# A change to a kernel

A Trainium2 kernel in Tile for eight cores. Each change is traced through the code before it is run; then its result is given, and at the end why.

## The inputs

From the reference program:

~~~python
kernel_name = 'mk_macaron_d1_jaxref_r8_6e2d94'
~~~

The reference program's inputs, by name, type and shape, before any split over the cores:

~~~text
L0_attn_x: bfloat16 [1, 2048, 128]
L0_attn_norm1_w: bfloat16 [128]
L0_attn_norm1_b: bfloat16 [128]
L0_attn_norm2_w: bfloat16 [128]
L0_attn_norm2_b: bfloat16 [128]
L0_attn_wq: bfloat16 [128, 128]
L0_attn_wk: bfloat16 [128, 128]
L0_attn_wv: bfloat16 [128, 128]
L0_attn_wo: bfloat16 [128, 128]
L0_attn_w1: bfloat16 [512, 128]
L0_attn_b1: bfloat16 [512]
L0_attn_w2: bfloat16 [128, 512]
L0_attn_b2: bfloat16 [128]
L0_attn_ls1: bfloat16 [128]
L0_attn_ls2: bfloat16 [128]
L0_ffn_Wr: bfloat16 [128, 8]
L0_ffn_Wu: bfloat16 [7, 128, 512]
L0_ffn_Wg: bfloat16 [7, 128, 512]
L0_ffn_Wd: bfloat16 [7, 512, 128]
L0_ffn_Wu_s: bfloat16 [128, 512]
L0_ffn_Wg_s: bfloat16 [128, 512]
L0_ffn_Wd_s: bfloat16 [512, 128]
~~~

## The kernel

This version passes the check below.

~~~python
import numpy as np
import concourse.bass as bass
import concourse.tile as tile
from concourse import mybir
from concourse.kernels.custom_comms.mesh import tile_mesh_allgather_device
F = mybir.dt.float32
B = mybir.dt.bfloat16
H = mybir.dt.float16
I32 = mybir.dt.int32
ACT = mybir.ActivationFunctionType
OP = mybir.AluOpType
AX = mybir.AxisListType
EPS = 1e-5
WINDOW = 125
CAP = 64
NS = 7 * CAP
RT8 = float(np.sqrt(8.0))
def input_shard_spec():
    return {"L0_attn_x": (None, ("core_a", "core_b", "hbm"), None)}
def _consts():
    import ml_dtypes
    i = np.arange(128)
    ident = np.eye(128)
    ustrict = (i[:, None] < i[None, :]).astype(np.float64)
    rm = np.zeros((128, 128))
    for e in range(128):
        j = e % 8
        if j < 4:
            rm[e + 4, e] = -1.0
        else:
            rm[e - 4, e] = 1.0
    own = ((i[None, :] - i[:, None] >= 0) & (i[None, :] - i[:, None] < WINDOW)).astype(np.float64)
    prev = ((i[None, :] + 128 - i[:, None]) < WINDOW).astype(np.float64)
    hd = i // 8
    before = (hd // 4) * 4 + (hd % 4 + 3) % 4
    bdrot = (hd[:, None] == before[None, :]).astype(np.float64)
    c1 = np.concatenate([ident, ustrict], 1).astype(ml_dtypes.bfloat16)
    c2 = np.concatenate([rm, own, prev, bdrot], 1).astype(ml_dtypes.bfloat16)
    qm = ((i[:, None] % 32) // 8 == np.arange(4)[None, :]).astype(np.float64)
    even = (qm[:, 0] + qm[:, 2])[:, None]
    c0, n0 = 75.0 * RT8 / 8.0, -1.02 / 8.0
    odd = 1.0 - even
    cf = np.concatenate([i[:, None], qm, even, odd, c0 * even, c0 * odd, n0 * even, n0 * odd, 0 * even + 1e-12], 1).astype(np.float32)
    inv = 1.0 / 10000.0 ** (np.arange(0, 8, 2) / 8.0)
    tab = np.zeros((8, 128, 642), np.float64)
    tabh = np.zeros((8, 128, 256), np.float64)
    for c in range(8):
        t = np.arange(256) + c * 256
        f = t[None, :] * inv[i % 4][:, None]
        fh = (t[None, 0:128] - 128) * inv[i % 4][:, None]
        tabh[c] = np.concatenate([np.cos(fh), np.sin(fh)], 1)
        tab[c, :, 0:256] = np.cos(f)
        tab[c, :, 256:512] = np.sin(f)
        tab[c, :, 512:640] = prev * (1.0 if c > 0 else 0.0)
        tab[c, :, 640:642] = 1.0 if c > 0 else 0.0
    return c1, c2, cf, tab.astype(np.float16), tabh.astype(np.float16)
class K:
    pass
def rsqrt(k, out, v, eps):
    k.nc.vector.tensor_scalar(out, v, eps, None, OP.add)
    k.nc.gpsimd.tensor_tensor(out, out, k.mhalf[:, 0:out.shape[1]], OP.pow)
def early_stats(k, src):
    nc = k.nc
    nc.vector.bn_stats(k.st[:, 1, :], src)
    nc.vector.bn_aggr(k.mv[:, 1, :], k.st[:, 1, :])
    rsqrt(k, k.r[:, 1:2], k.mv[:, 1, 1:2], EPS)
class Warm:
    def __init__(self, k):
        self.k, self.t = k, k.pp.tile([128, 512], F, name="warm", tag="a")
    def __call__(self, n):
        for _ in range(n):
            self.k.nc.tensor.matmul(self.t[:, 0:128], lhsT=self.k.ones[:], rhs=self.k.ones[:], start=True, stop=True)
class Acc:
    def __init__(self, nc):
        self.nc, self.start = nc, True
    def __call__(self, out, lhsT, rhs, stop=False):
        self.nc.tensor.matmul(out, lhsT=lhsT, rhs=rhs, start=self.start, stop=stop, skip_group_check=True)
        self.start = False
def moe(k, src, last, hooks, warm):
    nc, tc, wp, pp, dp = k.nc, k.tc, k.wp, k.pp, k.dp
    sfx = "_m2" if last else "_m1"
    def hook(n):
        if n in hooks:
            hooks[n]()
    st, mv, r = k.st, k.mv, k.r
    z = dp.tile([128, 2, 128], B, name="z" + sfx)
    m = dp.tile([128, 2], F, name="m" + sfx)
    mb = m[:].unsqueeze(2).broadcast_to([128, 2, 8])
    oh = dp.tile([128, 2, 8], B, name="oh" + sfx)
    def stats(b):
        nc.vector.bn_stats(st[:, b, :], src[:, b, :])
        nc.vector.bn_aggr(mv[:, b, :], st[:, b, :])
    def onehot():
        nc.vector.reduce_max(m[:], L[:], axis=AX.X)
        nc.vector.tensor_tensor(oh[:], L[:], mb, OP.is_ge)
    def zn(b):
        nc.vector.tensor_scalar(z[:, b, :], k.x2p[b] if last else src[:, b, :], mv[:, b, 0:1], r[:, b:b + 1], OP.subtract, OP.mult)
    def zt(b):
        nc.tensor.transpose(zp[:, b * 128:(b + 1) * 128], z[:, b, :], k.ident)
    zp = pp.tile([128, 256], B, name="zp", tag="b")
    R = pp.tile([128, 2, 8], F, name="R", tag="b")
    nc.tensor.matmul(R[:], lhsT=k.ones[0:1, :], rhs=k.base[0:1, 0:2, :], start=True, stop=False)
    if last:
        L = k.L
        onehot()
        zn(1)
        nc.vector.bn_stats(st[:, 0, :], k.x2p[0])
    else:
        tp = pp.tile([128, 256], B, name="tpb", tag="b")
        xT = dp.tile([128, 256], B, name="xTb")
        for b in range(2):
            nc.tensor.transpose(tp[:, b * 128:(b + 1) * 128], src[:, b, :], k.ident)
        warm(4)
        stats(0)
        stats(1)
        rsqrt(k, r[:], mv[:, :, 1], EPS)
        hook("router")
        nc.vector.tensor_copy(xT[:], tp[:])
        L = pp.tile([128, 2, 8], F, name="L", tag="b")
        for b in range(2):
            nc.tensor.matmul(L[:, b, :], lhsT=xT[:, b * 128:(b + 1) * 128], rhs=k.Wr_hi[:], start=True, stop=False)
            nc.tensor.matmul(L[:, b, :], lhsT=xT[:, b * 128:(b + 1) * 128], rhs=k.Wr_lo[:], start=False, stop=True)
        warm(3)
        onehot()
    nc.tensor.matmul(R[:], lhsT=k.ustrict, rhs=oh[:], start=False, stop=False)
    nc.tensor.matmul(R[:, 1, :], lhsT=k.ones[:], rhs=oh[:, 0, :], start=False, stop=True)
    warm(11 if last else 3)
    sl = dp.tile([128, 2, 8], F, name="sl" + sfx)
    slot = dp.tile([128, 2], F, name="slot" + sfx)
    ta = dp.tile([128, 2, 8], F, name="ta" + sfx)
    tb = dp.tile([128, 2, 8], F, name="tb" + sfx)
    P = dp.tile([128, 2, NS], B, name="P" + sfx)
    slot_h = dp.tile([128, 2], H, name="sloth" + sfx)
    zT = dp.tile([128, 256], B, name="zT" + sfx)
    srow = pp.tile([128, 256], F, name="srow", tag="b")
    xg = [pp.tile([128, w], F, name="xg", tag="b") for w in (4 * CAP, 3 * CAP)]
    xs = dp.tile([128, NS], B, name="xs" + sfx)
    def pm(lo, hi):
        for b in range(2):
            nc.vector.tensor_scalar(P[:, b, lo:hi], k.iota_h[:, lo:hi], slot[:, b:b + 1], None, OP.is_equal)
    def gather(i):
        lo, hi = ((0, 4 * CAP), (4 * CAP, NS))[i]
        for b in range(2):
            nc.tensor.matmul(xg[i][:], lhsT=z[:, b, :], rhs=P[:, b, lo:hi], start=(b == 0), stop=(b == 1))
    if last:
        nc.vector.tensor_tensor(sl[:], oh[:], R[:], OP.mult)
        nc.vector.bn_aggr(mv[:, 0, :], st[:, 0, :])
        nc.vector.tensor_reduce(slot[:], sl[:], axis=AX.X, op=OP.add)
        rsqrt(k, r[:, 0:1], mv[:, 0, 1:2], EPS)
        nc.vector.tensor_tensor(ta[:], mb, L[:], OP.subtract)
        zt(1)
        warm(4)
        pm(0, 4 * CAP)
        zn(0)
        zt(0)
    else:
        zn(0)
        zt(0)
        nc.vector.tensor_tensor(sl[:], oh[:], R[:], OP.mult)
        zn(1)
        zt(1)
        warm(4)
        nc.vector.tensor_reduce(slot[:], sl[:], axis=AX.X, op=OP.add)
        nc.vector.tensor_tensor(ta[:], mb, L[:], OP.subtract)
        pm(0, 4 * CAP)
    nc.scalar.copy(zT[:], zp[:])
    gather(0)
    pm(4 * CAP, NS)
    gather(1)
    nc.vector.tensor_copy(slot_h[:], slot[:])
    nc.gpsimd.tensor_tensor(ta[:], ta[:], r[:].unsqueeze(2).broadcast_to([128, 2, 8]), OP.mult)
    nc.scalar.copy(xs[:, 0:4 * CAP], xg[0][:])
    if last:
        for b in range(2):
            nc.scalar.copy(src[:, b, :], k.x2p[b])
    nc.scalar.activation(tb[:], ta[:], ACT.Tanh, scale=0.5)
    nc.vector.tensor_copy(xs[:, 4 * CAP:], xg[1][:])
    hs = dp.tile([128, 4, 256], B, name="hs" + sfx)
    tiles = {}
    def shA(cc):
        ag, au = tiles["s", cc] = [pp.tile([128, 512], F, name="a", tag="a") for _ in range(2)]
        for a, W in ((ag, k.Wg_s), (au, k.Wu_s)):
            for c in range(2):
                nc.tensor.matmul(a[:, c * 256:(c + 1) * 256], lhsT=W[:, 2 * cc + c::4], rhs=zT[:], start=True, stop=True)
    def shS(cc):
        ag, au = tiles["s", cc]
        s = dp.tile([128, 512], B, name="s" + sfx, tag="s", bufs=3)
        nc.scalar.activation(s[:], ag[:], ACT.Silu)
        nc.vector.scalar_tensor_tensor(hs[:, 2 * cc:2 * cc + 2, :].rearrange("p c t -> p (c t)"), s[:], 0.5, au[:], OP.mult, OP.mult)
    shA(0)
    nc.gpsimd.tensor_scalar(ta[:], tb[:], 1.0, None, OP.add)
    nc.gpsimd.tensor_scalar(tb[:], tb[:], -1.0, 1.0, OP.mult, OP.add)
    nc.vector.reciprocal(ta[:], ta[:])
    nc.gpsimd.tensor_tensor(ta[:], ta[:], tb[:], OP.mult)
    shS(0)
    shA(1)
    for b in range(2):
        nc.tensor.matmul(srow[:, b * 128:(b + 1) * 128], lhsT=slot_h[:, b:b + 1].broadcast_to([128, 128]), rhs=k.ident, start=True, stop=True)
    p = dp.tile([128, 2], F, name="p" + sfx)
    nc.vector.tensor_reduce(p[:], ta[:], axis=AX.X, op=OP.add)
    ph = dp.tile([128, 2], H, name="ph" + sfx)
    with nc.allow_low_precision(reason="weight of a bf16 operand"):
        nc.vector.reciprocal(ph[:], p[:])
    shS(1)
    srow_h = dp.tile([128, 256], H, name="srowh" + sfx)
    nc.scalar.copy(srow_h[:], srow[:])
    PT = dp.tile([128, 4, 256], B, name="PT" + sfx)
    tok = (lambda b: slice(b, None, 2)) if last else (lambda b: slice(b * 128, (b + 1) * 128))
    y = dp.tile([128, 4, 128], B, name="y" + sfx)
    ps = dp.tile([128, 4], F, name="psl" + sfx)
    pq = pp.tile([128, 4], F, name="pq", tag="b")
    yps = [pp.tile([128, 2, 128], F, name="yp", tag="b") for _ in range(2)]
    acc = pp.tile([128, 2, 128], F, name="acc", tag="b")
    add = Acc(nc)
    hts = {}
    NE = (2, 2, 2, 1)
    if last:
        k.oh2 = oh
    else:
        k.oh1 = oh
    def eA(g):
        ag, au = tiles["e", g] = [pp.tile([128, 512], F, name="a", tag="a") for _ in range(2)]
        for a, W in ((ag, k.Wg), (au, k.Wu)):
            for i in range(NE[g]):
                e = 2 * g + i
                for c in range(4):
                    o = (i * 4 + c) * CAP
                    nc.tensor.matmul(a[:, o:o + CAP], lhsT=W[:, e, c::4], rhs=xs[:, e * CAP:(e + 1) * CAP], start=True, stop=True)
    def eS(g):
        (ag, au), w = tiles["e", g], NE[g] * CAP
        s = dp.tile([128, 512], B, name="s" + sfx, tag="s", bufs=3)
        nc.scalar.activation(s[:, 0:4 * w], ag[:, 0:4 * w], ACT.Silu)
        h = hts[g] = dp.tile([128, 512], B, name="h" + sfx, tag="h", bufs=3)
        nc.vector.tensor_tensor(h[:, 0:4 * w], s[:, 0:4 * w], au[:, 0:4 * w], OP.mult)
    def eD(g):
        for i in range(NE[g]):
            for c in range(4):
                o = (i * 4 + c) * CAP
                nc.tensor.matmul(yps[g % 2][i * CAP:(i + 1) * CAP, g // 2, :], lhsT=hts[g][:, o:o + CAP], rhs=k.Wd[:, 2 * g + i, c, :], start=(c == 0), stop=(c == 3))
    def eY(g):
        w = NE[g] * CAP
        nc.scalar.activation(y[0:w, g, :], yps[g % 2][0:w, g // 2, :], ACT.Copy, scale=ps[0:w, g:g + 1])
    def eC(g):
        w = NE[g] * CAP
        for b in range(2):
            add(acc[:, b, :], PT[0:w, g, tok(b)], y[0:w, g, :], stop=(g == 3))
    def ePT(g):
        w = NE[g] * CAP
        eng = nc.gpsimd if g else nc.vector
        eng.tensor_scalar(PT[0:w, g, :], srow_h[0:w, :], float(g * 128), k.iota_p[0:w, 0:1], OP.subtract, OP.is_equal)
    eA(0)
    for gg in range(4):
        for b in range(2):
            ww = min(128, NS - 128 * gg)
            nc.tensor.matmul(pq[0:ww, gg:gg + 1], lhsT=P[:, b, gg * 128:gg * 128 + ww], rhs=ph[:, b:b + 1], start=(b == 0), stop=(b == 1))
    eA(1)
    eS(0)
    nc.vector.tensor_copy(ps[:, 0:3], pq[:, 0:3])
    nc.vector.tensor_copy(ps[0:64, 3:4], pq[0:64, 3:4])
    for g in range(4):
        ePT(g)
    def shD(b):
        for c in range(4):
            add(acc[:, b, :], hs[:, c, tok(b)], k.Wd_s[:, c, :])
    shD(0)
    eS(1)
    eA(2)
    eD(0)
    eS(2)
    eY(0)
    shD(1)
    eA(3)
    eD(1)
    eS(3)
    if last:
        for b in range(2):
            for q in range(2):
                add(acc[64 * q:64 * q + 64, b, :], k.ident_f[:, b::2], src[:, q, :])
    else:
        add(acc[:], k.ident, src[:])
        hook("prep")
    eC(0)
    eY(1)
    eD(2)
    eY(2)
    eC(1)
    eD(3)
    eY(3)
    eC(2)
    if last:
        flags(k)
    eC(3)
    return acc
def flags(k):
    nc, dp = k.nc, k.dp
    cnt = k.pp.tile([128, 48], F, name="cnt", tag="b")
    nc.tensor.matmul(cnt[:], lhsT=k.ones[0:1, :], rhs=k.lim[:], start=True, stop=False)
    for i, oh in enumerate((k.oh1, k.oh2)):
        for b in range(2):
            nc.tensor.matmul(cnt[:, 8 * i:8 * i + 8], lhsT=k.ones[:], rhs=oh[:, b, :], start=False, stop=False)
    nc.tensor.matmul(cnt[:, 16:48], lhsT=k.ones[:], rhs=k.bad, start=False, stop=True)
    fl = dp.tile([128, 2], F, name="fl")
    flb = dp.tile([128, 2], B, name="flb")
    nc.vector.tensor_reduce(fl[:, 0:1], cnt[:, 0:16], axis=AX.X, op=OP.add)
    nc.vector.reduce_max(fl[:, 1:2], cnt[:], axis=AX.X)
    nc.vector.tensor_scalar(flb[:], fl[:, 0:1].broadcast_to([128, 2]), float(512 - 2 * (7 * CAP + 4096)), fl[:, 1:2], OP.subtract, OP.max)
    tile_mesh_allgather_device(k.tc, k.flx[:], flb[:], "R p f -> S p R f", replica_groups=[list(range(8))])
def attention(k, x1, hooks):
    nc, tc, wp, pp, dp = k.nc, k.tc, k.wp, k.pp, k.dp
    warm = Warm(k)
    st = dp.tile([128, 2, 6], F, name="sta")
    mv = dp.tile([128, 2, 2], F, name="mva")
    for b in range(2):
        nc.vector.bn_stats(st[:, b, :], x1[:, b, :])
    for b in range(2):
        nc.vector.bn_aggr(mv[:, b, :], st[:, b, :])
    r1 = dp.tile([128, 2], F, name="r1")
    r12 = dp.tile([128, 2], F, name="r12")
    rsqrt(k, r12[:], mv[:, :, 1], EPS * EPS / (1.0 + EPS))
    rsqrt(k, r1[:], mv[:, :, 1], EPS)
    x1s = dp.tile([128, 2, 128], F, name="x1s")
    nc.vector.tensor_copy(x1s[:], x1[:])
    hooks["weights"]()
    hooks["ffn_w1"]()
    warm(2)
    zh = dp.tile([128, 2, 128], B, name="zh")
    zhp = pp.tile([128, 256], B, name="zhp", tag="b")
    hT = dp.tile([128, 256], B, name="hT")
    for b in range(2):
        nc.vector.tensor_scalar(zh[:, b, :], x1[:, b, :], mv[:, b, 0:1], r12[:, b:b + 1], OP.subtract, OP.mult)
        nc.tensor.transpose(zhp[:, b * 128:(b + 1) * 128], zh[:, b, :], k.ident)
    hooks["ffn_w2"]()
    nc.vector.tensor_scalar(hT[:], zhp[:], k.vec[:, 0:1], k.vec[:, 1:2], OP.mult, OP.add)
    zr = dp.tile([128, 2, 128], F, name="zr")
    raw = pp.tile([128, 2, 256], F, name="raw", tag="b")
    rot = pp.tile([128, 2, 256], F, name="rot", tag="b")
    for t, i in ((rot, 1), (raw, 0)):
        nc.tensor.matmul(t[:, 0, :], lhsT=k.wkT[:, i * 128:i * 128 + 128], rhs=hT[:], start=True, stop=True)
        nc.tensor.matmul(t[:, 1, :], lhsT=k.wqT[:, i * 128:i * 128 + 128], rhs=hT[:], start=True, stop=True)
    vp = pp.tile([128, 2, 128], F, name="vp", tag="b")
    for b in range(2):
        nc.tensor.matmul(vp[:, b, :], lhsT=hT[:, b * 128:(b + 1) * 128], rhs=k.wvT[:], start=True, stop=True)
    hx = k.hx
    sq = dp.tile([128, 2, 256], B, name="sq")
    trot = dp.tile([128, 2, 256], B, name="trot")
    traw = dp.tile([128, 2, 256], B, name="traw")
    kqr = dp.tile([128, 2, 256], B, name="kqr")
    kr, qr = kqr[:, 0, :], kqr[:, 1, :]
    kmx = dp.tile([128, 2], F, name="kmx")
    kq = dp.tile([128, 2], F, name="kq")
    cos = k.tab[:, 0:256].unsqueeze(1).broadcast_to([128, 2, 256])
    sin = k.tab[:, 256:512].unsqueeze(1).broadcast_to([128, 2, 256])
    nc.vector.tensor_tensor(trot[:], rot[:], sin, OP.mult)
    nc.scalar.activation(sq[:], raw[:], ACT.Square)
    nc.vector.tensor_copy(k.hflag[:], k.tab[:, 640:641])
    nc.gpsimd.tensor_scalar(k.qmaskh[:], k.qmask, k.hflag[:, 0:1], None, OP.mult)
    knqn = pp.tile([128, 2, 2, 128], F, name="knqn", tag="b")
    kn, qn = knqn[:, 0], knqn[:, 1]
    nc.tensor.matmul(knqn[:], lhsT=k.bdrot, rhs=sq[:], start=True, stop=True)
    nc.scalar.copy(hx[:, 128:256], vp[:, 1, :])
    warm(8)
    nc.vector.tensor_tensor(traw[:], raw[:], cos, OP.mult)
    nc.vector.reduce_max(kmx[:], kn, axis=AX.X)
    nc.vector.tensor_tensor(qr, traw[:, 1, :], trot[:, 1, :], OP.add)
    nc.vector.tensor_tensor(kq[:, 1:2], kmx[:, 0:1], kmx[:, 1:2], OP.max)
    nc.vector.tensor_tensor(kr, traw[:, 0, :], trot[:, 0, :], OP.add)
    km = dp.tile([128, 4, 3, 128], B, name="km")
    va = dp.tile([128, 3, 16, 9], B, name="va")
    nc.gpsimd.memset(va[:, :, :, 8:9], 1.0)
    qm = dp.tile([128, 2, 2, 128], B, name="qm")
    bnd = dp.tile([128, 2, 128], F, name="bnd")
    def shift_a(qb):
        nc.scalar.activation(bnd[:, qb, :], qn[:, qb, :], ACT.Ln, scale=kq[:, qb:qb + 1], bias=k.tiny[:, 0:1])
        nc.scalar.activation(bnd[:, qb, :], bnd[:, qb, :], ACT.Exp, scale=0.5)
    def shift_b(qb, q, eng):
        eng.tensor_scalar(qm[:, qb, q, :], qr[:, qb * 128:qb * 128 + 128], (k.meven, k.modd)[q], (k.codd, k.ceven)[q], OP.mult, OP.add)
    def shift_c(qb):
        for q, mk in ((0, k.nodd), (1, k.neven)):
            nc.vector.scalar_tensor_tensor(qm[:, qb, q, :], bnd[:, qb, :], mk, qm[:, qb, q, :], OP.mult, OP.add)
    kr2 = kr.rearrange("p (b t) -> p b t", b=2)
    def qmk(j):
        j = j % 4
        return k.qmask[:, j:j + 1]
    shift_a(1)
    shift_b(1, 0, nc.gpsimd)
    shift_b(1, 1, nc.vector)
    nc.vector.tensor_scalar(km[:, 0, 1:3, :], kr2, qmk(0), qmk(1), OP.mult, OP.add)
    nc.scalar.activation(km[:, 2, 1:3, :], kr2, ACT.Identity, bias=qmk(3), scale=qmk(2))
    nc.vector.tensor_scalar(km[:, 1, 1:3, :], kr2, qmk(1), qmk(2), OP.mult, OP.add)
    nc.scalar.activation(km[:, 3, 1:3, :], kr2, ACT.Identity, bias=qmk(0), scale=qmk(3))
    shift_c(1)
    nc.gpsimd.tensor_copy(hx[:, 256:257], kmx[:, 1:2])
    nc.gpsimd.tensor_copy(hx[:, 0:128], kr[:, 128:256])
    nc.vector.tensor_copy(va[:, 1:3, :, 0:8], vp[:].rearrange("p b (h d) -> p b h d", d=8))
    with tc.collective(replica_groups=[list(range(8))], shared_outs=[k.every[:]], sems=1) as cc:
        (recv,) = cc.sems
        cc.remote_dma_broadcast_einops(k.every[:], hx[:], remote_sem=recv, repeat="R p f -> S p R f")
        for q in range(2):
            shift_b(0, q, nc.gpsimd)
        cc.wait_inc(recv, 16, acquire=[k.every[:]])
    halo = lambda a, b: k.every[:, bass.ds(k.hslot, 1), a:b].rearrange("p a f -> p (a f)")
    nc.gpsimd.tensor_scalar(kq[:, 0:1], halo(256, 257), k.hflag[:, 0:1], kmx[:, 0:1], OP.mult, OP.max)
    for j in range(4):
        nc.gpsimd.tensor_scalar(km[:, j, 0, :], halo(0, 128), k.qmaskh[:, j:j + 1], qmk(j + 1), OP.mult, OP.add)
    nc.gpsimd.tensor_copy(va[:, 0, :, 0:8], halo(128, 256).rearrange("p (h d) -> p h d", d=8))
    for b in (1, 0):
        nc.gpsimd.tensor_scalar(zr[:, b, :], x1s[:, b, :], mv[:, b, 0:1], r1[:, b:b + 1], OP.subtract, OP.mult)
    xb = dp.tile([128, 2, 128], F, name="xb")
    h2T = dp.tile([128, 2, 128], B, name="h2T")
    chunks = [(qb, kb, g) for qb, kb in ((1, 1), (1, 2), (0, 1), (0, 0)) for g in range(4)]
    sc, Pt, ops, opa = {}, {}, {}, {}
    def cS(c):
        for i in range(2):
            sc[c + i] = pp.tile([128, 512], F, name="s", tag="a")
        for j in range(4):
            for i in range(2):
                qb, kb, g = chunks[c + i]
                nc.tensor.matmul(sc[c + i][:, j * 128:(j + 1) * 128], lhsT=km[32 * g:32 * g + 32, j, kb, :],
                                 rhs=qm[32 * g:32 * g + 32, qb, j % 2, :], start=True, stop=True)
    def cE(c):
        P = Pt[c] = dp.tile([128, 4, 128], B, name="Pa", tag="Pa", bufs=8)
        nc.scalar.activation(P[:].rearrange("p h q -> p (h q)"), sc[c][:], ACT.Exp, scale=1.0 / RT8)
    def cM(c):
        qb, kb, g = chunks[c]
        mask = k.own if kb == qb + 1 else (k.tab[:, 512:640] if qb == 0 else k.prev)
        nc.vector.tensor_tensor(Pt[c][:], Pt[c][:], mask.unsqueeze(1).broadcast_to([128, 4, 128]), OP.mult)
    def cV(c):
        qb, kb, g = chunks[c]
        if qb not in ops:
            ops[qb] = pp.tile([128, 16, 9], F, name="op", tag="b")
            opa[qb] = Acc(nc)
        for h in range(4):
            opa[qb](ops[qb][:, g * 4 + h, :], Pt[c][:, h, :], va[:, kb, g * 4 + h, :], stop=(c % 8 >= 4))
    rd = dp.tile([128, 2, 16], F, name="rd")
    bad = dp.tile([128, 2, 16], B, name="bad")
    k.bad = bad[:].rearrange("p a b -> p (a b)")
    o = dp.tile([128, 2, 128], B, name="o")
    oT = dp.tile([128, 2, 128], B, name="oT")
    st2 = dp.tile([128, 2, 6], F, name="st2")
    mv2 = dp.tile([128, 2, 2], F, name="mv2")
    rb = dp.tile([128, 2], F, name="rb")
    zb = dp.tile([128, 2, 128], B, name="zb")
    fps, fos = {}, {}
    xbT = dp.tile([128, 2, 128], F, name="xbT")
    def t1(qb):
        op = ops[qb]
        nc.vector.reciprocal(rd[:, qb, :], op[:, :, 8])
        nc.gpsimd.tensor_scalar(bad[:, qb, :], rd[:, qb, :], 1e30, None, OP.is_gt)
        nc.vector.tensor_tensor(o[:, qb, :].rearrange("p (h d) -> p h d", d=8), op[:, :, 0:8], rd[:, qb, :].unsqueeze(2).broadcast_to([128, 16, 8]), OP.mult)
    aos = {}
    def t2a(qb):
        ao = aos[qb] = pp.tile([128, 128], F, name="ao", tag="b")
        nc.tensor.matmul(ao[:], lhsT=k.ident_f[:], rhs=zr[:, qb, :], start=True, stop=False)
    def t2p(qb):
        oTp = pp.tile([128, 128], B, name="oTp", tag="b")
        nc.tensor.transpose(oTp[:], o[:, qb, :], k.ident)
        return oTp
    def t2(qb, oTp):
        nc.vector.tensor_copy(oT[:, qb, :], oTp[:])
        nc.tensor.matmul(aos[qb][:], lhsT=oT[:, qb, :], rhs=k.woT[:], start=False, stop=True)
    def t3(qb):
        ao = aos[qb]
        nc.vector.bn_stats(st2[:, qb, :], ao[:])
        nc.vector.bn_aggr(mv2[:, qb, :], st2[:, qb, :])
        rsqrt(k, rb[:, qb:qb + 1], mv2[:, qb, 1:2], EPS)
        nc.vector.tensor_tensor(xb[:, qb, :], x1s[:, qb, :], ao[:], OP.add)
    def t4(qb):
        nc.vector.tensor_scalar(zb[:, qb, :], aos[qb][:], mv2[:, qb, 0:1], rb[:, qb:qb + 1], OP.subtract, OP.mult)
        zbp = pp.tile([128, 128], B, name="zbp", tag="b")
        nc.tensor.transpose(zbp[:], zb[:, qb, :], k.ident)
        return zbp
    def t4b(qb):
        fp = fps[qb] = pp.tile([128, 4, 128], F, name="fp", tag="a")
        fadd = fps[qb, 0] = Acc(nc)
        for c in range(4):
            fadd(fp[:, c, :], k.b1row[0:1, c::4], k.ones[0:1, :])
    def t5(qb, zbp):
        nc.vector.tensor_scalar(h2T[:, qb, :], zbp[:], k.vec[:, 2:3], k.vec[:, 3:4], OP.mult, OP.add)
        for c in range(4):
            fps[qb, 0](fps[qb][:, c, :], k.w1T[:, c, :], h2T[:, qb, :], stop=True)
    def t6a(qb):
        xbp = pp.tile([128, 128], F, name="xbp", tag="b")
        nc.tensor.transpose(xbp[:], xb[:, qb, :], k.ident_f[:])
        return xbp
    def t6b(qb, xbp):
        nc.vector.tensor_copy(xbT[:, qb, :], xbp[:])
    def t6(qb):
        t6b(qb, t6a(qb))
    cS(0)
    cS(2)
    def step(c):
        if c == 3:
            hooks["router2"]()
            for b in (1, 0):
                nc.gpsimd.tensor_tensor(x1s[:, b, :], x1s[:, b, :], k.b2bc[:], OP.add)
        elif c == 9:
            t1(1)
            t2a(1)
        elif c == 12:
            t2(1, t2p(1))
        elif c == 14:
            t2a(0)
    for c in range(16):
        cE(c)
        if c == 3:
            nc.scalar.activation(bnd[:, 0, :], qn[:, 0, :], ACT.Ln, scale=kq[:, 0:1], bias=k.tiny[:, 0:1])
        if c == 4:
            nc.scalar.activation(bnd[:, 0, :], bnd[:, 0, :], ACT.Exp, scale=0.5)
        if c == 15:
            nc.scalar.preload_act_table(ACT.Gelu)
        if c == 5:
            shift_c(0)
        cM(c)
        if c > 1:
            cV(c - 2)
        if c % 2 == 1 and c + 3 < 16:
            cS(c + 3)
        step(c)
    cV(14)
    cV(15)
    t3(1)
    t4b(1)
    t1(0)
    oTp = t2p(0)
    zbp = t4(1)
    t2(0, oTp)
    xbp = t6a(1)
    t5(1, zbp)
    fT = dp.tile([128, 2, 4, 128], B, name="fT")
    nc.scalar.activation(fT[:, 1], fps[1][:], ACT.Gelu)
    warm = Warm(k)
    t3(0)
    t6b(1, xbp)
    t4b(0)
    warm(4)
    x2 = dp.tile([128, 2, 128], F, name="x2")
    k.L = pp.tile([128, 2, 8], F, name="L2", tag="b")
    def f0(qb):
        fo = fos[qb] = pp.tile([128, 128], F, name="fo", tag="b")
        nc.tensor.matmul(fo[:], lhsT=k.ident_f[:], rhs=xb[:, qb, :], start=True, stop=False)
        nc.tensor.matmul(k.L[:, qb, :], lhsT=xbT[:, qb, :], rhs=k.Wr_c[:], start=True, stop=False)
    def f1(qb):
        fo = fos[qb]
        for c in range(4):
            nc.tensor.matmul(k.L[:, qb, :], lhsT=fT[:, qb, c, :], rhs=k.w2r[:, c, :], start=False, stop=(c == 3))
        for c in range(4):
            nc.tensor.matmul(fo[:], lhsT=fT[:, qb, c, :], rhs=k.w2T[:, c, :], start=False, stop=(c == 3))
    f0(1)
    zbp = t4(0)
    xbp = t6a(0)
    f1(1)
    t5(0, zbp)
    t6b(0, xbp)
    f0(0)
    warm(1)
    nc.scalar.activation(fT[:, 0], fps[0][:], ACT.Gelu)
    nc.scalar.preload_act_table(ACT.Silu)
    k.x2p = [fos[0][:], fos[1][:]]
    k.pre()
    f1(0)
    return x2, warm
def dense_moe(k, src, nb, dst):
    nc, pp, dp = k.nc, k.pp, k.dp
    def tile(shape, dt, name):
        return dp.tile(shape, dt, name="dm_" + name, tag="dm_" + name, bufs=1)
    for b in range(nb):
        x = src[:, b, :]
        st, mv, r = tile([128, 6], F, "st"), tile([128, 2], F, "mv"), tile([128, 1], F, "r")
        nc.vector.bn_stats(st[:], x)
        nc.vector.bn_aggr(mv[:], st[:])
        rsqrt(k, r[:], mv[:, 1:2], EPS)
        tp = pp.tile([128, 128], F, name="dm_tp", tag="b")
        nc.tensor.transpose(tp[:], x, k.ident_f[:])
        xT = tile([128, 128], F, "xT")
        nc.vector.tensor_copy(xT[:], tp[:])
        L = pp.tile([128, 8], F, name="dm_L", tag="b")
        nc.tensor.matmul(L[:], lhsT=xT[:], rhs=k.Wr_c[:], start=True, stop=True)
        m, oh, ta, tb, p = tile([128, 1], F, "m"), tile([128, 8], F, "oh"), tile([128, 8], F, "ta"), tile([128, 8], F, "tb"), tile([128, 1], F, "p")
        nc.vector.reduce_max(m[:], L[:], axis=AX.X)
        nc.vector.tensor_tensor(oh[:], L[:], m[:].broadcast_to([128, 8]), OP.is_ge)
        nc.vector.tensor_tensor(oh[:], oh[:], k.first[:], OP.mult)
        nc.vector.reduce_max(p[:], oh[:], axis=AX.X)
        nc.vector.tensor_tensor(oh[:], k.first[:], p[:].broadcast_to([128, 8]), OP.is_equal)
        nc.vector.tensor_tensor(ta[:], m[:].broadcast_to([128, 8]), L[:], OP.subtract)
        nc.vector.tensor_scalar(ta[:], ta[:], r[:, 0:1], None, OP.mult)
        nc.scalar.activation(tb[:], ta[:], ACT.Tanh, scale=0.5)
        nc.vector.tensor_scalar(ta[:], tb[:], 1.0, None, OP.add)
        nc.vector.reciprocal(ta[:], ta[:])
        nc.vector.tensor_scalar(tb[:], tb[:], -1.0, 1.0, OP.mult, OP.add)
        nc.vector.tensor_tensor(ta[:], ta[:], tb[:], OP.mult)
        nc.vector.tensor_reduce(p[:], ta[:], axis=AX.X, op=OP.add)
        nc.vector.reciprocal(p[:], p[:])
        nc.vector.tensor_scalar(oh[:], oh[:], p[:, 0:1], None, OP.mult)
        z = tile([128, 128], B, "z")
        nc.vector.tensor_scalar(z[:], x, mv[:, 0:1], r[:, 0:1], OP.subtract, OP.mult)
        zp = pp.tile([128, 128], B, name="dm_zp", tag="b")
        nc.tensor.transpose(zp[:], z[:], k.ident)
        zT = tile([128, 128], B, "zT")
        nc.vector.tensor_copy(zT[:], zp[:])
        nc.vector.tensor_copy(dst[:, b, :], x)
        for e in range(8):
            up, gp = (pp.tile([128, 512], F, name="dm_a", tag="a") for _ in range(2))
            for t, W in ((gp, k.Wg_s[:] if e == 7 else k.Wg[:, e, :]), (up, k.Wu_s[:] if e == 7 else k.Wu[:, e, :])):
                for c in range(4):
                    nc.tensor.matmul(t[:, c * 128:(c + 1) * 128], lhsT=W[:, c::4], rhs=zT[:], start=True, stop=True)
            s, h = tile([128, 512], B, "s"), tile([128, 512], B, "h")
            nc.scalar.activation(s[:], gp[:], ACT.Silu)
            nc.vector.tensor_tensor(h[:], s[:], up[:], OP.mult)
            yp = pp.tile([128, 128], F, name="dm_y", tag="b")
            for c in range(4):
                nc.tensor.matmul(yp[:], lhsT=h[:, c * 128:(c + 1) * 128], rhs=k.Wd_s[:, c, :] if e == 7 else k.Wd[:, e, c, :], start=(c == 0), stop=(c == 3))
            nc.vector.scalar_tensor_tensor(dst[:, b, :], yp[:], 0.5 if e == 7 else oh[:, e:e + 1], dst[:, b, :], OP.mult, OP.add)
def slow_path(k, xt, xo):
    nc, pp, dp = k.nc, k.pp, k.dp
    def tile(shape, dt, name, bufs=1):
        return dp.tile(shape, dt, name="sl_" + name, tag="sl_" + name, bufs=bufs)
    xf = tile([128, 3, 128], F, "xf")
    x1 = tile([128, 3, 128], F, "x1")
    tile_mesh_allgather_device(k.tc, k.every_x[:], xt[:, 1, :], "R p f -> S p R f", replica_groups=[list(range(8))])
    nc.gpsimd.tensor_copy(xf[:, 0, :], k.every_x[:, bass.ds(k.hslot, 1), :].rearrange("p a f -> p (a f)"))
    nc.vector.tensor_copy(xf[:, 1:3, :], xt[:])
    dense_moe(k, xf, 3, x1)
    st, mv, r1, r12 = tile([128, 3, 6], F, "st"), tile([128, 3, 2], F, "mv"), tile([128, 3], F, "r1"), tile([128, 3], F, "r12")
    hp = pp.tile([128, 384], B, name="sl_hp", tag="b")
    zh, hT = tile([128, 128], B, "zh", 2), tile([128, 384], B, "hT")
    for b in range(3):
        nc.vector.bn_stats(st[:, b, :], x1[:, b, :])
        nc.vector.bn_aggr(mv[:, b, :], st[:, b, :])
        rsqrt(k, r12[:, b:b + 1], mv[:, b, 1:2], EPS * EPS / (1.0 + EPS))
        rsqrt(k, r1[:, b:b + 1], mv[:, b, 1:2], EPS)
        nc.vector.tensor_scalar(zh[:], x1[:, b, :], mv[:, b, 0:1], r12[:, b:b + 1], OP.subtract, OP.mult)
        nc.tensor.transpose(hp[:, b * 128:(b + 1) * 128], zh[:], k.ident)
    nc.vector.tensor_scalar(hT[:], hp[:], k.vec[:, 0:1], k.vec[:, 1:2], OP.mult, OP.add)
    rope = tile([128, 2, 384], B, "rope")
    t0, t1 = tile([128, 384], F, "t0"), tile([128, 384], F, "t1")
    for q, w in ((0, k.wkT), (1, k.wqT)):
        for i, t in ((0, t0), (1, t1)):
            ps = pp.tile([128, 384], F, name="sl_p", tag="b")
            nc.tensor.matmul(ps[:], lhsT=w[:, i * 128:i * 128 + 128], rhs=hT[:], start=True, stop=True)
            nc.vector.tensor_tensor(t[:, 0:128], ps[:, 0:128], k.tabh[:, i * 128:i * 128 + 128], OP.mult)
            nc.vector.tensor_tensor(t[:, 128:384], ps[:, 128:384], k.tab[:, i * 256:i * 256 + 256], OP.mult)
        nc.vector.tensor_tensor(rope[:, q, :], t0[:], t1[:], OP.add)
    vp = pp.tile([128, 3, 128], F, name="sl_v", tag="b")
    for b in range(3):
        nc.tensor.matmul(vp[:, b, :], lhsT=hT[:, b * 128:(b + 1) * 128], rhs=k.wvT[:], start=True, stop=True)
    v = tile([128, 3, 128], B, "v")
    nc.vector.tensor_copy(v[:], vp[:])
    qj = tile([128, 4, 256], B, "qj")
    for j in range(4):
        nc.vector.tensor_scalar(qj[:, j, :], rope[:, 1, 128:384], k.qmask[:, j:j + 1], None, OP.mult)
    add = tile([128, 2, 256], F, "add")
    pm = tile([128, 128], B, "pm")
    nc.vector.tensor_copy(pm[:], k.tab[:, 512:640])
    for qb in range(2):
        mp = pp.tile([128, 256], B, name="sl_m", tag="b")
        nc.tensor.transpose(mp[:, 0:128], pm[:] if qb == 0 else k.prev, k.ident)
        nc.tensor.transpose(mp[:, 128:256], k.own, k.ident)
        nc.vector.tensor_scalar(add[:, qb, :], mp[:], -1.0, 1e30, OP.add, OP.mult)
    x2 = tile([128, 2, 128], F, "x2")
    for qb in range(2):
        o = tile([128, 128], B, "o")
        for h in range(16):
            g, j = h // 4, h % 4
            s = pp.tile([128, 256], F, name="sl_s", tag="a")
            nc.tensor.matmul(s[:], lhsT=qj[32 * g:32 * g + 32, j, qb * 128:qb * 128 + 128], rhs=rope[32 * g:32 * g + 32, 0, qb * 128:qb * 128 + 256], start=True, stop=True)
            sm, mx, den, P = tile([128, 256], F, "sm"), tile([128, 1], F, "mx"), tile([128, 1], F, "den"), tile([128, 256], B, "P")
            nc.vector.tensor_tensor(sm[:], s[:], add[:, qb, :], OP.add)
            nc.vector.reduce_max(mx[:], sm[:], axis=AX.X)
            nc.vector.tensor_scalar(mx[:], mx[:], -1.0 / RT8, None, OP.mult)
            nc.scalar.activation(P[:], sm[:], ACT.Exp, scale=1.0 / RT8, bias=mx[:, 0:1], accum_out=den[:, 0:1])
            nc.vector.reciprocal(den[:], den[:])
            tp = pp.tile([128, 256], B, name="sl_t", tag="b")
            PT = tile([128, 256], B, "PT")
            for i in range(2):
                nc.tensor.transpose(tp[:, i * 128:i * 128 + 128], P[:, i * 128:i * 128 + 128], k.ident)
            nc.vector.tensor_copy(PT[:], tp[:])
            op = pp.tile([128, 8], F, name="sl_o", tag="b")
            for i in range(2):
                nc.tensor.matmul(op[:], lhsT=PT[:, i * 128:i * 128 + 128], rhs=v[:, qb + i, h * 8:h * 8 + 8], start=(i == 0), stop=(i == 1))
            nc.vector.tensor_scalar(o[:, h * 8:h * 8 + 8], op[:], den[:, 0:1], None, OP.mult)
        tp = pp.tile([128, 128], B, name="sl_t2", tag="b")
        nc.tensor.transpose(tp[:], o[:], k.ident)
        oT = tile([128, 128], B, "oT")
        nc.vector.tensor_copy(oT[:], tp[:])
        ao = pp.tile([128, 128], F, name="sl_ao", tag="b")
        nc.tensor.matmul(ao[:], lhsT=oT[:], rhs=k.woT[:], start=True, stop=True)
        b1, zb, h2 = tile([128, 128], F, "b1"), tile([128, 128], B, "zb"), tile([128, 128], B, "h2")
        st2, mv2, rb = tile([128, 6], F, "st2"), tile([128, 2], F, "mv2"), tile([128, 1], F, "rb")
        nc.vector.tensor_scalar(b1[:], x1[:, qb + 1, :], mv[:, qb + 1, 0:1], r1[:, qb + 1:qb + 2], OP.subtract, OP.mult)
        nc.vector.tensor_tensor(b1[:], b1[:], ao[:], OP.add)
        nc.vector.bn_stats(st2[:], b1[:])
        nc.vector.bn_aggr(mv2[:], st2[:])
        rsqrt(k, rb[:], mv2[:, 1:2], EPS)
        nc.vector.tensor_scalar(zb[:], b1[:], mv2[:, 0:1], rb[:, 0:1], OP.subtract, OP.mult)
        nc.tensor.transpose(tp[:], zb[:], k.ident)
        nc.vector.tensor_scalar(h2[:], tp[:], k.vec[:, 2:3], k.vec[:, 3:4], OP.mult, OP.add)
        fp = pp.tile([128, 4, 128], F, name="sl_fp", tag="b")
        fT = tile([128, 4, 128], B, "fT")
        for c in range(4):
            nc.tensor.matmul(fp[:, c, :], lhsT=k.w1T[:, c, :], rhs=h2[:], start=True, stop=False)
            nc.tensor.matmul(fp[:, c, :], lhsT=k.b1row[0:1, c::4], rhs=k.ones[0:1, :], start=False, stop=True)
        nc.scalar.activation(fT[:], fp[:], ACT.Gelu)
        fo = pp.tile([128, 128], F, name="sl_fo", tag="b")
        for c in range(4):
            nc.tensor.matmul(fo[:], lhsT=fT[:, c, :], rhs=k.w2T[:, c, :], start=(c == 0), stop=False)
        nc.tensor.matmul(fo[:], lhsT=k.ones[0:1, :], rhs=k.b2s[0:1, :], start=False, stop=True)
        nc.vector.tensor_tensor(b1[:], b1[:], x1[:, qb + 1, :], OP.add)
        nc.vector.tensor_tensor(x2[:, qb, :], b1[:], fo[:], OP.add)
    x3 = tile([128, 2, 128], F, "x3")
    dense_moe(k, x2, 2, x3)
    for b in range(2):
        for q in range(2):
            yp = pp.tile([64, 128], F, name="sl_y", tag="b")
            nc.tensor.matmul(yp[:], lhsT=k.ident_f[:, b::2], rhs=x3[:, q, :], start=True, stop=True)
            nc.vector.tensor_copy(xo[64 * q:64 * q + 64, b, :], yp[:])
def kernel(tc, ins, outs):
    nc = tc.nc
    out = outs[0]
    k = K()
    k.nc, k.tc = nc, tc
    i_ = {n.replace("L0_attn_", "").replace("L0_ffn_", ""): v[:] for n, v in ins.items()}
    c1, c2, cf, tab, tabh = _consts()
    c1_d = nc.inline_tensor(c1, name="cst_1")
    c2_d = nc.inline_tensor(c2, name="cst_2")
    cf_d = nc.inline_tensor(cf, name="cst_f")
    tab_d = nc.inline_tensor(tab, name="cst_tab")
    tabh_d = nc.inline_tensor(tabh, name="cst_tabh")
    with tc.sbuf_pool(name="w", bufs=1) as wp, tc.sbuf_pool(name="d", bufs=1) as dp, tc.psum_pool(name="ps", bufs=1) as pp0, \
            tc.manual_schedule(engines={nc.tensor.engine, nc.vector.engine, nc.scalar.engine, nc.gpsimd.engine}):
        k.wp, k.dp = wp, dp
        class PP:
            def tile(self, shape, dt, name, tag):
                return pp0.tile(shape, dt, name=name, tag=tag, bufs=4)
        k.pp = pp = PP()
        xt = wp.tile([128, 2, 128], B, name="xt")
        nc.sync.dma_start(out=xt[:], in_=i_["x"][0].rearrange("(b p) d -> p b d", p=128))
        c1t = wp.tile([128, 256], B, name="c1t")
        nc.scalar.dma_start(out=c1t[:], in_=c1_d[:])
        k.ident, k.ustrict = c1t[:, 0:128], c1t[:, 128:256]
        Wr = wp.tile([128, 8], B, name="Wr")
        nc.gpsimd.dma_start(out=Wr[:], in_=i_["Wr"])
        k.Wu_s = wp.tile([128, 512], B, name="Wu_s")
        k.Wg_s = wp.tile([128, 512], B, name="Wg_s")
        k.Wd_s = wp.tile([128, 4, 128], B, name="Wd_s")
        nc.scalar.dma_start(out=k.Wg_s[:], in_=i_["Wg_s"])
        nc.sync.dma_start(out=k.Wu_s[:], in_=i_["Wu_s"])
        nc.scalar.preload_act_table(ACT.Silu)
        cft = wp.tile([128, 12], F, name="cft")
        nc.gpsimd.dma_start(out=cft[:], in_=cf_d[:])
        k.iota_p, k.qmask, k.meven, k.modd = cft[:, 0:1], cft[:, 1:5], cft[:, 5:6], cft[:, 6:7]
        k.ceven, k.codd, k.neven, k.nodd, k.tiny = (cft[:, 7 + j:8 + j] for j in range(5))
        vrow = wp.tile([6, 128], B, name="vrow")
        k.b1row = wp.tile([1, 512], B, name="b1row")
        br = wp.tile([1, 2, 128], B, name="br")
        k.Wu = wp.tile([128, 7, 512], B, name="Wu")
        k.Wg = wp.tile([128, 7, 512], B, name="Wg")
        k.Wd = wp.tile([128, 7, 4, 128], B, name="Wd")
        k.tab = wp.tile([128, 642], H, name="tab")
        c2t = wp.tile([128, 512], B, name="c2t")
        k.rm2, k.own, k.prev, k.bdrot = c2t[:, 0:128], c2t[:, 128:256], c2t[:, 256:384], c2t[:, 384:512]
        wsm = {n: wp.tile([128, 128], B, name=n + "_sb") for n in ("wk", "wq", "wv", "wo")}
        w1s = wp.tile([128, 4, 128], B, name="w1s")
        w2s = wp.tile([128, 512], B, name="w2s")
        def load_up(lo, hi):
            nc.sync.dma_start(out=k.Wg[:, lo:hi, :], in_=i_["Wg"][lo:hi].rearrange("e p f -> p e f"))
            small()
            nc.sync.dma_start(out=k.Wu[:, lo:hi, :], in_=i_["Wu"][lo:hi].rearrange("e p f -> p e f"))
            small()
        def load_down(lo, hi):
            nc.sync.dma_start(out=k.Wd[:, lo:hi, :, :], in_=i_["Wd"][lo:hi].rearrange("e (p c) d -> p e c d", c=4))
            small()
        def load_experts(lo, hi):
            load_up(lo, hi)
            load_down(lo, hi)
        smalls = [(vrow[j:j + 1, :], n) for j, n in enumerate(["norm1_w", "norm1_b", "norm2_w", "norm2_b", "ls1", "ls2"])]
        smalls += [(k.b1row[:], "b1"), (br[:, 0, :], "b2"), (br[:, 1, :], "ls2")]
        def small():
            if smalls:
                dst, n = smalls.pop(0)
                nc.sync.dma_start(out=dst, in_=i_[n].unsqueeze(0))
        load_experts(0, 2)
        nc.sync.dma_start(out=k.Wd_s[:], in_=i_["Wd_s"].rearrange("(p c) d -> p c d", c=4))
        load_experts(2, 4)
        pid = nc.sync.partition_id()
        load_up(4, 6)
        load_up(6, 7)
        load_down(4, 6)
        load_down(6, 7)
        nc.sync.dma_start(out=c2t[:], in_=c2_d[:])
        for n in ("wk", "wq", "wv"):
            nc.sync.dma_start(out=wsm[n][:], in_=i_[n])
        nc.sync.dma_start(out=w1s[:], in_=i_["w1"].rearrange("(p c) d -> p c d", c=4))
        nc.sync.dma_start(out=w2s[:], in_=i_["w2"])
        nc.sync.dma_start(out=wsm["wo"][:], in_=i_["wo"])
        nc.sync.dma_start(out=k.tab[:], in_=tab_d[bass.ds(pid, 1), :, :].rearrange("a p f -> (a p) f"))
        k.tabh = wp.tile([128, 256], H, name="tabh")
        nc.sync.dma_start(out=k.tabh[:], in_=tabh_d[bass.ds(pid, 1), :, :].rearrange("a p f -> (a p) f"))
        gpid = nc.gpsimd.partition_id()
        k.hslot = nc.gpsimd.snap((gpid + 7) % 8)
        k.ones = wp.tile([128, 128], B, name="ones")
        nc.vector.memset(k.ones[:], 1.0)
        k.first = wp.tile([128, 8], F, name="first")
        for e in range(8):
            nc.vector.memset(k.first[:, e:e + 1], float(8 - e))
        k.mhalf = wp.tile([128, 2], F, name="mhalf")
        nc.vector.memset(k.mhalf[:], -0.5)
        mcol = wp.tile([128, 128], B, name="mcol")
        nc.vector.memset(mcol[:], 1.0 / 128.0)
        k.base = wp.tile([1, 2, 8], B, name="base")
        for e in range(8):
            nc.vector.memset(k.base[:, :, e:e + 1], float(CAP * e) if e < 7 else 16384.0)
        k.iota_h = wp.tile([128, NS], H, name="iota_h")
        nc.gpsimd.iota(k.iota_h[:], pattern=[[1, NS]], base=0, channel_multiplier=0, allow_small_or_imprecise_dtypes=True)
        warm = Warm(k)
        warm(18)
        wm = pp.tile([128, 8], F, name="wm", tag="b")
        nc.tensor.matmul(wm[:], lhsT=mcol[:], rhs=Wr[:], start=True, stop=True)
        k.Wr_c = wp.tile([128, 8], F, name="Wr_c")
        k.Wr_hi = wp.tile([128, 8], B, name="Wr_hi")
        k.Wr_lo = wp.tile([128, 8], B, name="Wr_lo")
        k.ident_f = wp.tile([128, 128], F, name="ident_f")
        k.vec = wp.tile([128, 6], F, name="vec")
        k.wkT = wp.tile([128, 256], B, name="wkT")
        k.wqT = wp.tile([128, 256], B, name="wqT")
        k.wvT = wp.tile([128, 128], B, name="wvT")
        k.woT = wp.tile([128, 128], B, name="woT")
        k.w1T = wp.tile([128, 4, 128], B, name="w1T")
        k.w2T = wp.tile([128, 4, 128], B, name="w2T")
        k.w2r = wp.tile([128, 4, 8], B, name="w2r")
        k.b2s = wp.tile([1, 128], B, name="b2s")
        k.hx = wp.tile([128, 258], B, name="hx")
        k.every = wp.tile([128, 8, 258], B, name="every_h")
        k.qmaskh = wp.tile([128, 4], F, name="qmaskh")
        k.every_x = wp.tile([128, 8, 128], B, name="every_x")
        k.hflag = wp.tile([128, 1], F, name="hflag")
        k.b2bc = wp.tile([128, 128], F, name="b2bc")
        w2x = wp.tile([128, 512], B, name="w2x")
        wos = wp.tile([128, 128], B, name="wos")
        def router():
            nc.vector.tensor_tensor(k.Wr_c[:], Wr[:], wm[:], OP.subtract)
            nc.vector.tensor_copy(k.Wr_hi[:], k.Wr_c[:])
            nc.vector.tensor_tensor(k.Wr_lo[:], k.Wr_c[:], k.Wr_hi[:], OP.subtract)
        def prep():
            vp_ = pp.tile([128, 6], B, name="vecp", tag="b")
            nc.tensor.transpose(vp_[:], vrow[:], k.ident[0:6, 0:6])
            nc.vector.tensor_copy(k.vec[:], vp_[:])
            nc.vector.tensor_scalar(k.vec[:, 0:1], k.vec[:, 0:1], float((1.0 + EPS) ** -0.5), None, OP.mult)
            nc.gpsimd.tensor_copy(k.ident_f[:], k.ident)
            nc.gpsimd.memset(k.hx[:, 256:258], 0.0)
            nc.gpsimd.tensor_tensor(k.b2s[:], br[:, 0, :], br[:, 1, :], OP.mult)
        def weights():
            for n, dst in (("wk", k.wkT), ("wq", k.wqT)):
                t = pp.tile([128, 256], F, name="wtp", tag="b")
                nc.tensor.matmul(t[:, 0:128], lhsT=wsm[n][:], rhs=k.ident, start=True, stop=True)
                nc.tensor.matmul(t[:, 128:256], lhsT=wsm[n][:], rhs=k.rm2, start=True, stop=True)
                nc.scalar.copy(dst[:], t[:])
            t = pp.tile([128, 128], B, name="wtp2", tag="b")
            nc.tensor.transpose(t[:], wsm["wv"][:], k.ident)
            nc.scalar.copy(k.wvT[:], t[:])
            nc.scalar.preload_act_table_set("natural_log_exp_and_others")
            nc.vector.tensor_scalar(w2x[:], w2s[:], k.vec[:, 5:6], None, OP.mult)
            nc.vector.tensor_scalar(wos[:], wsm["wo"][:], k.vec[:, 4:5], None, OP.mult)
        def ffn_w1():
            t = pp.tile([128, 4, 128], B, name="wtp3", tag="b")
            for c in range(4):
                nc.tensor.transpose(t[:, c, :], w1s[:, c, :], k.ident)
            nc.scalar.copy(k.w1T[:], t[:])
        def ffn_w2():
            t = pp.tile([128, 5, 128], B, name="wtp4", tag="b")
            for c in range(4):
                nc.tensor.transpose(t[:, c, :], w2x[:, c::4], k.ident)
            nc.tensor.transpose(t[:, 4, :], wos[:], k.ident)
            nc.scalar.copy(k.w2T[:], t[:, 0:4, :])
            nc.scalar.copy(k.woT[:], t[:, 4, :])
        def router2():
            t = pp.tile([128, 4, 8], F, name="w2rp", tag="b")
            for c in range(4):
                nc.tensor.matmul(t[:, c, :], lhsT=w2x[:, c::4], rhs=k.Wr_hi[:], start=True, stop=False)
                nc.tensor.matmul(t[:, c, :], lhsT=w2x[:, c::4], rhs=k.Wr_lo[:], start=False, stop=True)
            nc.vector.tensor_copy(k.w2r[:], t[:])
            b2p = pp.tile([128, 128], F, name="b2p", tag="b")
            nc.tensor.matmul(b2p[:], lhsT=k.ones[0:1, :], rhs=k.b2s[:], start=True, stop=True)
            nc.vector.tensor_copy(k.b2bc[:], b2p[:])
        def ln_tiles(sfx):
            k.st = dp.tile([128, 2, 6], F, name="st" + sfx)
            k.mv = dp.tile([128, 2, 2], F, name="mv" + sfx)
            k.r = dp.tile([128, 2], F, name="r" + sfx)
        def pre():
            ln_tiles("_m2")
            early_stats(k, k.x2p[1])
        k.pre = pre
        ln_tiles("_m1")
        k.lim = wp.tile([1, 48], B, name="lim")
        nc.gpsimd.memset(k.lim[:], 0.0)
        nc.gpsimd.memset(k.lim[:, 0:16], float(-CAP))
        nc.gpsimd.memset(k.lim[:, 7:16:8], -4096.0)
        k.flx = wp.tile([128, 8, 2], B, name="flx")
        k.xo = wp.tile([128, 256], B, name="xob")
        x1 = moe(k, xt, False, {"router": router, "prep": prep}, warm)
        x2, warm = attention(k, x1, {"weights": weights, "ffn_w1": ffn_w1, "ffn_w2": ffn_w2, "router2": router2})
        acc = moe(k, x2, True, {}, warm)
        fm = wp.tile([1, 1], F, name="fm")
        fi = wp.tile([1, 1], I32, name="fi")
        nc.vector.reduce_max(fm[:], k.flx[0:1], axis=AX.XY)
        nc.vector.tensor_scalar(fi[:], fm[:], 0.5, None, OP.is_gt)
        xo = k.xo
        nc.vector.tensor_copy(xo[:].rearrange("p (b d) -> p b d", b=2), acc[:])
        every = wp.tile([128, 8, 256], B, name="every")
        def exchange():
            tile_mesh_allgather_device(tc, every[:], xo[:], "R p f -> S p R f", replica_groups=[list(range(8))])
            nc.sync.dma_start(out=out[0].rearrange("(r p b) d -> p r (b d)", p=128, b=2), in_=every[:])
        exchange()
        reg = nc.values_load(fi[0:1, 0:1], min_val=0, max_val=1)
        with tc.If(reg > 0):
            slow_path(k, xt, xo[:].rearrange("p (b d) -> p b d", b=2))
            exchange()
~~~

## The check

Each version is built for the chip and then run in the instruction-level simulator with its race detector on. The run must end, and the outputs must be finite and agree with the reference within bounds. A version can fail by a data race, a semaphore race, a deadlock, NaN or inf, wrong values, a read of memory that it has not written, or a refusal by the build. The simulator fills memory that was never written with NaN and refuses most reads of bytes that still belong to an earlier tile. Tile gives a tile its slot at its first write; tiles of one tag take their slots in the order in which the code first writes them, while other ready work may be reordered; a deadlock over slots is found when the kernel is built. The race detector takes semaphore waits and drains, with what follows from them, as order. Queue order serves between TensorE's matmuls and transposes, except in the row-tile case below; on another engine it does not order a compute instruction's write after an earlier compute instruction's read, whatever the distance. It also counts as data races, when nothing orders them, two engines on one PSUM bank and 32-partition quadrant, reads included; two matmuls from different row tiles of one tiling mode into one bank and quadrant; and two Pool instructions in which different Q7 cores both read or both write the same 16 partitions, the cores being counted from each operand's start partition. A wait on an engine's compute instruction covers its earlier compute instructions. Most reads of SBUF or PSUM bytes last written under another tensor's name are refused, padding included.

## Change 1, to the kernel above

~~~diff
--- before.py
+++ after.py
@@ -248,7 +248,15 @@
         w = NE[g] * CAP
         eng = nc.gpsimd if g else nc.vector
         eng.tensor_scalar(PT[0:w, g, :], srow_h[0:w, :], float(g * 128), k.iota_p[0:w, 0:1], OP.subtract, OP.is_equal)
+    def srcadd(b):
+        if last:
+            for q in range(2):
+                add(acc[64 * q:64 * q + 64, b, :], k.ident_f[:, b::2], src[:, q, :])
+        else:
+            add(acc[:, b, :], k.ident, src[:, b, :])
     eA(0)
+    srcadd(0)
+    hook("prep")
     for gg in range(4):
         for b in range(2):
             ww = min(128, NS - 128 * gg)
@@ -268,27 +276,21 @@
     eD(0)
     eS(2)
     eY(0)
+    srcadd(1)
     shD(1)
     eA(3)
     eD(1)
     eS(3)
-    if last:
-        for b in range(2):
-            for q in range(2):
-                add(acc[64 * q:64 * q + 64, b, :], k.ident_f[:, b::2], src[:, q, :])
-    else:
-        add(acc[:], k.ident, src[:])
-        hook("prep")
     eC(0)
     eY(1)
     eD(2)
     eY(2)
-    eC(1)
     eD(3)
     eY(3)
-    eC(2)
     if last:
         flags(k)
+    eC(1)
+    eC(2)
     eC(3)
     return acc
 def flags(k):
@@ -901,8 +903,6 @@
         acc = moe(k, x2, True, {}, warm)
         fm = wp.tile([1, 1], F, name="fm")
         fi = wp.tile([1, 1], I32, name="fi")
-        nc.vector.reduce_max(fm[:], k.flx[0:1], axis=AX.XY)
-        nc.vector.tensor_scalar(fi[:], fm[:], 0.5, None, OP.is_gt)
         xo = k.xo
         nc.vector.tensor_copy(xo[:].rearrange("p (b d) -> p b d", b=2), acc[:])
         every = wp.tile([128, 8, 256], B, name="every")
@@ -910,6 +910,8 @@
             tile_mesh_allgather_device(tc, every[:], xo[:], "R p f -> S p R f", replica_groups=[list(range(8))])
             nc.sync.dma_start(out=out[0].rearrange("(r p b) d -> p r (b d)", p=128, b=2), in_=every[:])
         exchange()
+        nc.vector.reduce_max(fm[:], k.flx[0:1], axis=AX.XY)
+        nc.vector.tensor_scalar(fi[:], fm[:], 0.5, None, OP.is_gt)
         reg = nc.values_load(fi[0:1, 0:1], min_val=0, max_val=1)
         with tc.If(reg > 0):
             slow_path(k, xt, xo[:].rearrange("p (b d) -> p b d", b=2))
~~~

### Trace

1. The hunks, in order.
 - A new `srcadd(b)` adds `src` into `acc`. In the first MoE it makes one 128-partition matmul per block; in the last it makes two 64-partition matmuls.
 - `srcadd(0)` and `hook("prep")` now follow `eA(0)`, so `acc` (tag "b", 4 slots) and `vecp` get first writes before `pq`.
 - `srcadd(1)` goes before `shD(1)`; the old source block goes.
 - `eC(1)` and `eC(2)` move behind `eD(3)`, `eY(3)` and `flags(k)`.
 - `reduce_max` on `k.flx` and the `fi` write move after `exchange()`.

2. Is `src` ready at its new reader? In the first MoE it is `xt`, loaded by DMA and read earlier by the transposes. In the last, `nc.scalar.copy(src[:, b, :], k.x2p[b])` runs for both b before the Tanh, hence before `eA(0)` in program order. `k.ident_f` was written by the first MoE's `prep`. Both operands are fp32 there and both bf16 in the first MoE. Closed.

3. Does the new slot order jam? First MoE, tag "b": `acc`, `vecp`, `pq`, `yp`, `yp`. Earlier holders end at readers written before `eA(0)`: `zT` copy, both `xs` copies, `srow_h` copy, `sl`, `ta`. `vecp` ends at `nc.vector.tensor_copy(k.vec[:], vp_[:])`, which waits only on its transpose, and `pq` ends at the `ps` copies ahead of `eD(0)`. The second `yp` finds a slot. Last MoE: `acc`, `pq`, `yp`, `yp`, then `cnt` in the slot that `pq` left. No cycle.

4. Which matmul now carries `start`? `Acc` gives `start=True` to its first call only. Formerly that was `shD(0)`, c = 0, on `acc[:, 0, :]`: 128 partitions, four quadrants. In the first MoE it is now `add(acc[:, b, :], k.ident, src[:, b, :])`, again four quadrants. Block 1 then finds clear bits and overwrites. Closed for `last=False`.

5. Last MoE, b = 0, q = 0: output `acc[0:64, 0, :]`, lhsT `k.ident_f[:, 0::2]` (64 columns), `start=True`. The Trainium skill's PSUM page states that the clear covers the 2 KiB bank on only the 32-partition quadrants written: partitions 0 to 63 here. q = 1: output `acc[64:128, 0, :]`, `start=False`. Nothing clears quadrants 2 and 3 for this tile. Are their bits perhaps already clear?

6. Follow the slots. Before the last MoE, `fo1`, `L2`, `fo0` and `R` fill all four. `R` ends at `sl`, `L2` at `ta`; `fo0` and `fo1` last until the scalar `src` copies, written after the first `xs` copy.
 - `zp` and `xg0` take the slots of `R` and `L2`.
 - `gather(1)` comes next on TensorE. `src` copies wait behind the `xs` copy, but `zp` is freed earlier by the `zT` copy, so `xg1` can take that slot.
 - `srow` and `acc` follow, choosing from slots whose last users were `xg0`, `xg1`, `fo0`, `fo1`.

7. Those users set bits on all four quadrants: `xg0` on 256 columns, `xg1` on 192, and each `fo` on 128. All four cover fp32 columns 0 to 127, which are `acc[:, 0, :]`. A tile that would leave clear bits, the bf16 transposes in `zp`, could matter only if `acc` inherited its bank directly. By step 6 `xg1` reuses that slot; were it to wait for a `fo` slot instead, the choice for `acc` could include `zp`'s bank, so that exception rests on the free list. The free slot at `gather(1)` makes it unlikely.

8. So q = 1 adds `x3`'s residual rows onto old gather or FFN sums in partitions 64 to 127. `shD(0)` and every `eC` then accumulate on top. `xo` copies `acc`, and `exchange()` sends it out. The stale numbers are finite and of ordinary size. Might the simulator refuse the accumulate as a read of another tile's bytes? It follows the written bits, and the PSUM page describes this mistake as wrong numbers with no error; later reads see bytes written under `acc`. The refusal is possible, but less likely.

9. Remaining places. `eC(1)` after `eD(3)`: `y` has its own column per g, and `hts` has three buffers with g = 3 reusing g = 0's after `eD(0)`. `stop` still falls on g = 3. `flags` uses its own `cnt` bank and a full-partition start. The `fi` chain still precedes `values_load`, and `flx` is untouched by `exchange()`. All close.

10. Forecast: one fault, the half-partition opening matmul of `acc` in the last MoE, leaving quadrants 2 and 3 with old written bits. The build should go through and the run should end; output rows from partitions 64 to 127, block 0, should differ from the reference. A refused stale read ranks second.

Verdict before the run: it gives wrong values (chance of passing: 5 in 100).

### Result

The version read memory that it had not written, or went out of bounds.

~~~text
concourse.bass_interp.WorkerFailure: Worker process crashed during simulation: 1 (exit code 1), 2 (exit code 1), 3 (exit code 1), 4 (exit code 1), 5 (exit code 1), 6 (exit code 1), 7 (exit code 1), 8 (exit code 1)
Worker 1 raised RuntimeError: Attempt to read data for psum tensor acc_1058 (id: 84) accessed memory that's potentially conflicting with
- fo_937 (line 735, id: 71)
(The other workers' errors are in this exception's `raised`, and on stderr.)
~~~

## Trying a fix

Steps 5 to 8 found this fault. Tile acc_1058 (id 84) inherits a bank used by fo_937 (line 735, id 71); the q = 1 matmul accumulates on its old bits in partitions 64 to 127. Block 0 needs one clearing matmul per half.

~~~diff
--- before.py
+++ after.py
@@ -252,4 +252,5 @@
         if last:
             for q in range(2):
+                add.start = b == 0
                 add(acc[64 * q:64 * q + 64, b, :], k.ident_f[:, b::2], src[:, q, :])
         else:
~~~

Both b = 0 calls now clear, q = 0 quadrants 0 and 1, q = 1 quadrants 2 and 3, so neither clears the other's sum. Block 1, shD and eC never clear; they overwrite or add as intended. No tile or space is added. A small risk remains that the refusal hid a fault in the later flag read or the moved eC calls, but their operands and waits trace clean. Chance of passing: 86 in 100.

The patched version passed the check.

The patched version passed, which confirms that a second starting matmul for the upper half closes the refusal; it was not run on a chip. The patch cures the fault: each half clears its own two quadrants, and it touches one place, leaving the first MoE as it was. It adds no wait and gives up no part of the change, with both `srcadd` calls staying where the change put them.

## Why change 1 failed

The deciding rule is on the Trainium skill's PSUM page: a starting matmul clears the written bits of its bank on only the 32-partition quadrants that it writes, and a matmul without that flag adds where the bit is set. An add reads the old word, which here was written under another tensor's name.

Previously `shD(0)` opened `acc` with a 128-partition output, which cleared all four quadrants before the 64-partition adds. By the same page a chip would be harmed too: it would add the residual to stale values and report no error (not run).

The trace in hindsight. Steps 4 to 7 reached the mechanism, and step 6 listed the `fo` tiles among the possible previous tenants. Step 8 chose the wrong outcome. It asked "Might the simulator refuse the accumulate as a read of another tile's bytes?" and answered with the PSUM page's wrong numbers without error, which describes the chip.

The check's own text points to the simulator's answer: "Most reads of SBUF or PSUM bytes last written under another tensor's name are refused, padding included". An add where the bit is set makes that read at the `q = 1` matmul, before any byte there is written under `acc`, so step 8's "later reads see bytes written under `acc`" comes too late. Step 10 repeated the error by putting the refused read second. Step 8 also misnames the residual: `src` in the last MoE is `x2`, while `x3` belongs to `slow_path`.

Step 7 left the exact bank open through the `zp` exception; the message shows a `fo` tenant. The outcome did not need the precise one among `xg0`, `xg1`, `fo0` and `fo1`, since each leaves set bits under a foreign name.

To carry over. When a reordering makes partial-partition matmuls the first writes of a PSUM tile, check that each 32-partition quadrant that the tile uses is covered by a starting matmul before anything is accumulated there. If one is not and the earlier tenant left its bits set, expect this check to refuse the accumulate as a foreign read before any wrong value is compared.
